# DLRM tower: embedding gathers, pairwise kernel products and a three-layer MLP

A Trainium2 kernel in raw Bass, and a series of changes to it. Each change is traced through the code, then its result is given.

Eight tiles of 256 samples are run; in each, gpsimd gathers the embedding rows of 16 phases (two fields per phase) into eight `stage` slots, and the tensor engine transposes them. The scalar and vector engines split every embedding and every kernel piece into an upper part and a remainder, so that the fp32r matmuls of `form` keep all four products. For each of 64 items the tensor engine forms kernel products in two `t_ps` slots, the vector engine multiplies them by `e_t`, and a selector matmul sums them into `z_ps`. The 31 kernel pieces are staged only in the first tile, through rotating buffers, and the MLP of every tile but the last runs inside the next. The tensor, vector, scalar and sync engines walk the same items, gpsimd walks the phases, and cumulative semaphores order buffer reuse.

## The inputs

The reference program's inputs, by name, type and shape:

~~~text
dense_ctx: float32 [2048, 16]
ids: int32 [2048, 32]
tbl_0: float32 [1250, 64]
tbl_1: float32 [1250, 64]
tbl_2: float32 [1000, 64]
tbl_3: float32 [12500, 64]
tbl_4: float32 [125000, 64]
tbl_5: float32 [1250, 64]
tbl_6: float32 [1000, 64]
tbl_7: float32 [1250, 64]
tbl_8: float32 [1250, 64]
tbl_9: float32 [125000, 64]
tbl_10: float32 [1000, 64]
tbl_11: float32 [12500, 64]
tbl_12: float32 [1000, 64]
tbl_13: float32 [1000, 64]
tbl_14: float32 [125000, 64]
tbl_15: float32 [1000, 64]
tbl_16: float32 [1000, 64]
tbl_17: float32 [12500, 64]
tbl_18: float32 [1250, 64]
tbl_19: float32 [1000, 64]
tbl_20: float32 [12500, 64]
tbl_21: float32 [1000, 64]
tbl_22: float32 [1250, 64]
tbl_23: float32 [1000, 64]
tbl_24: float32 [1000, 64]
tbl_25: float32 [1000, 64]
tbl_26: float32 [1250, 64]
tbl_27: float32 [1250, 64]
tbl_28: float32 [12500, 64]
tbl_29: float32 [12500, 64]
tbl_30: float32 [1000, 64]
tbl_31: float32 [1000, 64]
W_top1: float32 [512, 512]
b_top1: float32 [512]
W_top2: float32 [512, 256]
b_top2: float32 [256]
W_top3: float32 [256, 1]
L0_rec_kernel: float32 [64, 496, 64]
~~~

## The kernel

This version passes the check below.

~~~python
from contextlib import ExitStack
import numpy as np
import concourse.bass as bass
from concourse import mybir
F32 = mybir.dt.float32
F32R = mybir.dt.float32r
I32 = mybir.dt.int32
U32 = mybir.dt.uint32
ALU = mybir.AluOpType
ACT = mybir.ActivationFunctionType
BATCH, FIELDS, DIM, DENSE = 2048, 32, 64, 16
H1, H2 = 512, 256
PAIRS = FIELDS * (FIELDS - 1) // 2
PHASES = FIELDS // 2
N = 256
SUBS = N // 128
TILES = BATCH // N
K_COLS = PAIRS * DIM
PIECE = 1024
PIECES = K_COLS // PIECE
K_LOADS = (PIECES + 1) // 2
Z_BLOCKS = (PAIRS + DENSE) // 128
H1_BLOCKS, H2_BLOCKS = H1 // 128, H2 // 128
MLP_STEPS = H1_BLOCKS + H2_BLOCKS + 1
MLP_AT = {n + 1: n for n in range(MLP_STEPS)}
STAGE_SLOTS = 8
MOVING_SLOTS = 4
T_SLOTS = 2
PROD_SLOTS = 4
SUM_LAG = 3
K_SLOTS = 5
def plan():
    k_order, at = [], {}
    for m in range(PHASES):
        at[(2 * m, 2 * m + 1)] = len(k_order) * DIM
        k_order.append((2 * m, 2 * m + 1))
        for k in ([m - 1] if m % 2 else []) + list(range(m - m % 2)):
            for c in (2 * m, 2 * m + 1):
                for r in (2 * k, 2 * k + 1):
                    at[(r, c)] = len(k_order) * DIM
                    k_order.append((r, c))
    items = []
    for m in range(PHASES):
        if m % 2:
            chunks = [(at[(2 * m - 2, c)], 2 * DIM, c) for c in (2 * m, 2 * m + 1)]
            chunks += [(at[(2 * n, 2 * n + 1)], DIM, 2 * n + 1) for n in (m - 1, m)]
            items.append({"m": m, "k": m - 1, "tail": m // 2, "chunks": chunks})
        for k in range(0, m - 1, 2):
            chunks = [(at[(2 * kk, c)], 2 * DIM, c) for kk in (k, k + 1) for c in (2 * m, 2 * m + 1)]
            items.append({"m": m, "k": k, "tail": None, "chunks": chunks})
    def pair_row(r, c):
        return r * (FIELDS - 1) - r * (r - 1) // 2 + c - r - 1
    z_rows = [None] * (PAIRS + DENSE)
    per_block = len(items) // Z_BLOCKS
    for i, item in enumerate(items):
        for q, (_, columns, c) in enumerate(item["chunks"]):
            row = 128 * (i // per_block) + 32 * q + 2 * (i % per_block)
            if columns == DIM:
                z_rows[row] = pair_row(c - 1, c)
                z_rows[row + 1] = PAIRS + 2 * item["tail"] + q - 2
            else:
                k = item["k"] + (q // 2 if item["tail"] is None else 0)
                z_rows[row] = pair_row(2 * k, c)
                z_rows[row + 1] = pair_row(2 * k + 1, c)
    assert sorted(z_rows) == list(range(PAIRS + DENSE))
    return [pair_row(r, c) for r, c in k_order], items, z_rows
HALVES = (slice(0, 64), slice(64, 128))
K_ORDER, ITEM_LIST, Z_ROWS = plan()
ITEMS = len(ITEM_LIST)
ITEMS_PER_BLOCK = ITEMS // Z_BLOCKS
FIRST_ITEM = [next(i for i, x in enumerate(ITEM_LIST) if x["m"] >= m) for m in range(PHASES)]
LAST_ITEM = [max(i for i, x in enumerate(ITEM_LIST) if m in {c // 2 for _, _, c in x["chunks"]})
             for m in range(PHASES)]
LAST_USE = [max(i for i, x in enumerate(ITEM_LIST) if k in (x["k"], x["k"] + 1))
            for k in range(PHASES)]
TAIL_ITEM = [i for i, x in enumerate(ITEM_LIST) if x["tail"] is not None]
EARLY = 4
PREPARE = {i: [] for i in range(ITEMS + 1)}
for _p in range(EARLY, PHASES):
    PREPARE[max(LAST_ITEM[_p - MOVING_SLOTS] + 1, FIRST_ITEM[_p] - 6, _p - 3)].append((0, _p))
for _p in range(EARLY - 1):
    PREPARE[FIRST_ITEM[PHASES - 1] + 2 + _p].append((1, _p))
PREPARE[ITEMS].append((1, EARLY - 1))
FIRST_EARLY = 2
PREPARE_FIRST = {i: [x for x in PREPARE[i] if x[0]] for i in range(ITEMS + 1)}
for _p in range(FIRST_EARLY, PHASES):
    PREPARE_FIRST[max(LAST_ITEM[_p - MOVING_SLOTS] + 1 if _p >= MOVING_SLOTS else 0,
                      FIRST_ITEM[_p] - min(6, max(0, _p - 6)))].insert(0, (0, _p))
def last_piece(i):
    return max(col + width - 1 for col, width, _ in ITEM_LIST[i]["chunks"]) // PIECE
K_LEAD = 8
K_AHEAD = 3
K_EARLY = {-2: 5, -1: 3, 0: 1, FIRST_ITEM[2]: 2, FIRST_ITEM[3]: 2, FIRST_ITEM[4]: 1,
           FIRST_ITEM[5]: 1, FIRST_ITEM[6]: 1, FIRST_ITEM[7]: 1}
K_LOWER_AT = {i: [] for i in range(-2, ITEMS)}
_place = [i for i, n in K_EARLY.items() for _ in range(n)]
for _piece in range(len(_place), PIECES):
    _first = next(i for i in range(ITEMS) if last_piece(i) >= _piece)
    _place.append(max(_place[-1], _first - K_LEAD))
K_UPPER_AT = {i: [] for i in range(-2, ITEMS)}
for _piece in range(PIECES):
    K_LOWER_AT[_place[_piece]].append(_piece)
    K_UPPER_AT[_place[max(0, _piece - K_AHEAD)]].append(_piece)
def wait_count(engine, semaphore, count):
    if isinstance(count, int) and count <= 0:
        return
    engine.wait_ge(semaphore, count)
def dlrm_tower(nc, ids, tables, kernel, w1, b1, w2, b2, w3, dense, sel_in, ident_in, y_out):
    ctx = ExitStack()
    with ctx:
        def sb(name, shape, dt=F32):
            return ctx.enter_context(nc.sbuf_tensor(name, shape, dt))
        def sem(name):
            return ctx.enter_context(nc.semaphore(name))
        k_halves = sb("k_halves", [128, K_COLS], F32R)
        stage = sb("stage", [128, STAGE_SLOTS, SUBS, 2 * DIM])
        e_t = sb("e_t", [128, PHASES, N])
        moving = sb("moving", [128, MOVING_SLOTS, 2, 2, N], F32R)
        prod = sb("prod", [128, PROD_SLOTS, 4, N])
        k_raw = sb("k_raw", [128, K_SLOTS - 1, PIECE])
        w1_sb = k_raw[:, 0:2, :].rearrange("p a (b n) -> p (a b) n", n=H1)
        w2_sb = k_raw[:, 2].rearrange("p (b n) -> p b n", n=H2)
        z_sb = sb("z_sb", [128, Z_BLOCKS, N])
        h1_sb = sb("h1_sb", [128, H1_BLOCKS, N])
        k_slot = [k_raw[:, s, :] for s in range(K_SLOTS - 1)] + [h1_sb[:].rearrange("p b n -> p (b n)")]
        y_sb = h1_sb[0:1, 0, :]
        h2_sb = sb("h2_sb", [128, H2_BLOCKS, N])
        w3_sb = sb("w3_sb", [128, H2_BLOCKS])
        b1_sb = sb("b1_sb", [128, H1_BLOCKS])
        b2_sb = sb("b2_sb", [128, H2_BLOCKS])
        sel = sb("sel", [128, 62])
        ident = sb("ident", [128, 128])
        idx = sb("idx", [128, 2, 32], I32)
        t_ps = ctx.enter_context(nc.psum_tensor("t_ps", [128, T_SLOTS, 4, N], F32))
        z_ps = ctx.enter_context(nc.psum_tensor("z_ps", [128, 2, 512], F32))
        e_ps = ctx.enter_context(nc.psum_tensor("e_ps", [128, 512], F32))
        mlp_ps = ctx.enter_context(nc.psum_tensor("mlp_ps", [128, 512], F32))
        ident_loaded = sem("ident_loaded")
        sel_loaded = sem("sel_loaded")
        mlp_weights_loaded = sem("mlp_weights_loaded")
        k_loaded = [sem(f"k_loaded{s}") for s in range(K_SLOTS)]
        k_rounded = sem("k_rounded")
        k_prepared = sem("k_prepared")
        idx_loaded = [sem(f"idx_loaded{h}") for h in range(2)]
        gathered = [sem(f"gathered{s}") for s in range(STAGE_SLOTS)]
        transposed = sem("transposed")
        upper_ready = sem("upper_ready")
        lower_ready = sem("lower_ready")
        moving_ready = sem("moving_ready")
        dense_loaded = [sem(f"dense_loaded{s}") for s in range(2)]
        half_formed = sem("half_formed")
        half_multiplied = sem("half_multiplied")
        item_summed = sem("item_summed")
        z_stored = sem("z_stored")
        mlp_formed = sem("mlp_formed")
        mlp_stored = sem("mlp_stored")
        y_written = sem("y_written")
        slots_granted = sem("slots_granted")
        def all_tiles(engine, tile):
            tile(0, True, False)
            with engine.Fori(1, TILES - 1) as t:
                tile(t, False, False)
            tile(TILES - 1, False, True)
        block = ctx.enter_context(nc.Block())
        @block.gpsimd
        def _(pool):
            half_pairs = PHASES // 2
            def load_idx(t, half):
                for s in range(STAGE_SLOTS):
                    wait_count(pool, gathered[s], (t * 2 + half - 1) * 64)
                pool.dma_start(idx[:, half, :], ids[t, half]).then_inc(idx_loaded[half], 16)
            def tile(t, first, last):
                for p in range(PHASES):
                    half = p // half_pairs
                    if p % half_pairs == 0:
                        pool.wait_ge(idx_loaded[half], (t + 1) * 16)
                    wait_count(pool, transposed, t * PHASES + p - STAGE_SLOTS + 1)
                    pool.sem_inc(slots_granted, 1)
                    for field in range(2):
                        for sub in range(SUBS):
                            column = (p % half_pairs) * 4 + 2 * field + sub
                            pool.indirect_dma_start(
                                stage[:, p % STAGE_SLOTS, sub, field * DIM:(field + 1) * DIM], None,
                                tables[2 * p + field],
                                bass.IndirectOffsetOnAxis(
                                    ap=idx[:, half, column:column + 1].bitcast(U32), axis=0),
                            ).then_inc(gathered[p % STAGE_SLOTS], 16)
                    if p == half_pairs - 1:
                        load_idx(t, 1)
                    if p == PHASES - 1 and not last:
                        load_idx(t + 1, 0)
            load_idx(0, 0)
            all_tiles(pool, tile)
        @block.sync
        def _(sp):
            def load_k(load):
                if load >= K_SLOTS:
                    sp.wait_ge(k_prepared, 2 * (load - K_SLOTS + 1))
                partitions = 128 if 2 * load + 1 < PIECES else 64
                sp.dma_start(k_slot[load % K_SLOTS][0:partitions], kernel[load, 0:partitions]
                             ).then_inc(k_loaded[load % K_SLOTS], 16)
            def after_piece(piece):
                if piece % 2 and piece // 2 + K_SLOTS < K_LOADS:
                    load_k(piece // 2 + K_SLOTS)
                if piece == PIECES - 1:
                    sp.wait_ge(k_prepared, PIECES)
                    for to, source in ((w1_sb, w1), (w2_sb, w2), (w3_sb[:], w3), (b1_sb[:], b1),
                                       (b2_sb[:], b2)):
                        sp.dma_start(to, source).then_inc(mlp_weights_loaded, 16)
            def load_dense(t, tail):
                i = TAIL_ITEM[tail]
                wait_count(sp, item_summed, t * ITEMS + i - PROD_SLOTS + 1)
                sp.dma_start(prod[DIM:DIM + 1, i % PROD_SLOTS, 2:4, :], dense[t, tail]
                             ).then_inc(dense_loaded[tail % 2], 16)
            def tile(t, first, last):
                for i in range(ITEMS):
                    if first:
                        for piece in K_LOWER_AT[i]:
                            after_piece(piece)
                    if i + 1 in TAIL_ITEM:
                        load_dense(t, TAIL_ITEM.index(i + 1))
                if not last:
                    load_dense(t + 1, 0)
            sp.dma_start(ident[:], ident_in).then_inc(ident_loaded, 16)
            load_k(0)
            load_k(1)
            sp.dma_start(sel[:], sel_in).then_inc(sel_loaded, 16)
            for load in range(2, K_SLOTS):
                load_k(load)
            load_dense(0, 0)
            for piece in K_LOWER_AT[-2] + K_LOWER_AT[-1]:
                after_piece(piece)
            all_tiles(sp, tile)
        @block.tensor
        def _(pe):
            def transpose_pair(t, p):
                g = t * PHASES + p
                uses = 2 * t + p // STAGE_SLOTS + 1
                pe.wait_ge(gathered[p % STAGE_SLOTS], uses * 64)
                wait_count(pe, upper_ready, g)
                for sub in range(SUBS):
                    last = nc.tensor.transpose(e_ps[:, sub * 128:(sub + 1) * 128],
                                               stage[:, p % STAGE_SLOTS, sub, :], ident[:])
                last.then_inc(transposed, 1)
            def form(t, i, first):
                item = ITEM_LIST[i]
                if first:
                    pe.wait_ge(k_prepared, last_piece(i) + 1)
                pe.wait_ge(moving_ready, t * PHASES + item["m"] + 1)
                for q, (col, width, c) in enumerate(item["chunks"]):
                    if q % 2 == 0:
                        wait_count(pe, half_multiplied, 2 * (t * ITEMS + i - T_SLOTS) + q // 2 + 1)
                    for half in range(2):
                        last = nc.tensor.matmul(
                            t_ps[0:width, i % T_SLOTS, q, :], k_halves[:, col:col + width],
                            moving[:, (c // 2) % MOVING_SLOTS, c % 2, half, :],
                            start=(half == 0), stop=(half == 1))
                    if q % 2:
                        last.then_inc(half_formed, 1)
            def sum_item(t, i):
                item = ITEM_LIST[i]
                blk, s = divmod(i, ITEMS_PER_BLOCK)
                pe.wait_ge(half_multiplied, 2 * (t * ITEMS + i + 1))
                if item["tail"] is not None:
                    tail = item["tail"]
                    pe.wait_ge(dense_loaded[tail % 2], (t * (len(TAIL_ITEM) // 2) + tail // 2 + 1) * 16)
                if s == 0:
                    wait_count(pe, z_stored, t * Z_BLOCKS + blk - 1)
                for q, (_, width, _) in enumerate(item["chunks"]):
                    rows = 128 if width == 2 * DIM else DIM + 1
                    last = nc.tensor.matmul(
                        z_ps[32 * q:32 * q + 32, blk % 2, 0:N], sel[0:rows, 30 - 2 * s:62 - 2 * s],
                        prod[0:rows, i % PROD_SLOTS, q, :],
                        start=(s == 0), stop=(s == ITEMS_PER_BLOCK - 1))
                last.then_inc(item_summed, 1)
            def sum_two(t, i, first):
                if i >= 0:
                    sum_item(t, i)
                    sum_item(t, i + 1)
                elif not first:
                    sum_item(t - 1, ITEMS + i)
                    sum_item(t - 1, ITEMS + i + 1)
            def mlp_step(t, n):
                if n == 0:
                    pe.wait_ge(mlp_weights_loaded, 5 * 16)
                    pe.wait_ge(z_stored, (t + 1) * Z_BLOCKS)
                else:
                    pe.wait_ge(mlp_stored, t * MLP_STEPS + n)
                if n < H1_BLOCKS:
                    out, source, blocks = mlp_ps[:, 0:N], z_sb, Z_BLOCKS
                    weights = w1_sb[:, :, n * 128:(n + 1) * 128]
                elif n < MLP_STEPS - 1:
                    j = n - H1_BLOCKS
                    out, source, blocks = mlp_ps[:, 0:N], h1_sb, H1_BLOCKS
                    weights = w2_sb[:, :, j * 128:(j + 1) * 128]
                else:
                    out, source, blocks = mlp_ps[0:1, 0:N], h2_sb, H2_BLOCKS
                    weights = w3_sb[:].unsqueeze(2)
                for b in range(blocks):
                    last = nc.tensor.matmul(out, weights[:, b, :], source[:, b, :], start=(b == 0),
                                            stop=(b == blocks - 1))
                last.then_inc(mlp_formed, 1)
            def tile(t, first, last):
                for i in range(ITEMS + 1):
                    for ahead, p in (PREPARE_FIRST if first else PREPARE)[i]:
                        if not (last and ahead):
                            transpose_pair(t + ahead, p)
                    if i < ITEMS:
                        form(t, i, first)
                        if i == 0:
                            sum_two(t, -2, first)
                        elif i % 2 and i > 1:
                            sum_two(t, i - SUM_LAG, first)
                        if i in MLP_AT and not first:
                            mlp_step(t - 1, MLP_AT[i])
            pe.wait_ge(ident_loaded, 16)
            for p in range(FIRST_EARLY):
                transpose_pair(0, p)
            pe.wait_ge(sel_loaded, 16)
            all_tiles(pe, tile)
            sum_two(TILES, -2, False)
            for n in range(MLP_STEPS):
                mlp_step(TILES - 1, n)
        @block.vector
        def _(dve):
            def k_lower(piece):
                dve.wait_ge(k_rounded, piece + 1)
                here, there = HALVES[piece % 2], HALVES[1 - piece % 2]
                cols = slice(piece * PIECE, (piece + 1) * PIECE)
                nc.vector.tensor_tensor(k_halves[there, cols], k_slot[piece // 2 % K_SLOTS][here],
                                        k_halves[here, cols], ALU.subtract).then_inc(k_prepared, 1)
            def e_lower(t, p):
                dve.wait_ge(upper_ready, t * PHASES + p + 1)
                for field, here in enumerate(HALVES):
                    done = nc.vector.tensor_tensor(
                        moving[here, p % MOVING_SLOTS, field, 1, :], e_t[here, p, :],
                        moving[here, p % MOVING_SLOTS, field, 0, :], ALU.subtract)
                done.then_inc(lower_ready, 1)
            def multiply(t, i):
                item = ITEM_LIST[i]
                k, slot, target = item["k"], i % T_SLOTS, prod[:, i % PROD_SLOTS]
                wait_count(dve, item_summed, t * ITEMS + i - PROD_SLOTS + 1)
                for h in range(2):
                    dve.wait_ge(half_formed, 2 * (t * ITEMS + i) + h + 1)
                    if h == 0 or item["tail"] is None:
                        nc.vector.tensor_tensor(
                            target[:, 2 * h:2 * h + 2, :], t_ps[:, slot, 2 * h:2 * h + 2, :],
                            e_t[:, k + h:k + h + 1, :].to_broadcast([128, 2, N]), ALU.mult
                        ).then_inc(half_multiplied, 1)
                    else:
                        nc.vector.tensor_tensor(
                            target[0:DIM, 2:4, :], t_ps[0:DIM, slot, 2:4, :], e_t[0:DIM, k:k + 2, :],
                            ALU.mult).then_inc(half_multiplied, 1)
            def prepare(t, i, first, last):
                for ahead, p in (PREPARE_FIRST if first else PREPARE)[i]:
                    if not (last and ahead):
                        e_lower(t + ahead, p)
            def tile(t, first, last):
                for i in range(ITEMS):
                    if first:
                        prepare(t, i, first, last)
                        for piece in K_LOWER_AT[i]:
                            k_lower(piece)
                    multiply(t, i)
                    if not first:
                        prepare(t, i, first, last)
                prepare(t, ITEMS, first, last)
            for p in range(FIRST_EARLY):
                for piece in K_LOWER_AT[p - FIRST_EARLY]:
                    k_lower(piece)
                e_lower(0, p)
            all_tiles(dve, tile)
        @block.scalar
        def _(act):
            def k_upper(piece):
                load = piece // 2
                act.wait_ge(k_loaded[load % K_SLOTS], (load // K_SLOTS + 1) * 16)
                here = HALVES[piece % 2]
                nc.scalar.copy(k_halves[here, piece * PIECE:(piece + 1) * PIECE],
                               k_slot[load % K_SLOTS][here]).then_inc(k_rounded, 1)
            def e_upper(t, p):
                act.wait_ge(transposed, t * PHASES + p + 1)
                if not isinstance(t, int) or t > 0:
                    act.wait_ge(half_multiplied, 2 * ((t - 1) * ITEMS + LAST_USE[p] + 1))
                nc.scalar.copy(e_t[:, p, :], e_ps[:, 0:N])
                before = t if p >= MOVING_SLOTS else t - 1
                wait_count(act, half_formed, 2 * (before * ITEMS + LAST_ITEM[p - MOVING_SLOTS] + 1))
                for field, here in enumerate(HALVES):
                    done = nc.scalar.copy(moving[here, p % MOVING_SLOTS, field, 0, :],
                                          e_ps[here, 0:N])
                done.then_inc(upper_ready, 1)
            def e_across(t, p):
                act.wait_ge(lower_ready, t * PHASES + p + 1)
                for field, here in enumerate(HALVES):
                    done = nc.scalar.copy(moving[HALVES[1 - field], p % MOVING_SLOTS, field],
                                          moving[here, p % MOVING_SLOTS, field])
                done.then_inc(moving_ready, 1)
            def store_z(t, blk):
                act.wait_ge(item_summed, t * ITEMS + (blk + 1) * ITEMS_PER_BLOCK)
                nc.scalar.copy(z_sb[:, blk, :], z_ps[:, blk % 2, 0:N]).then_inc(z_stored, 1)
            def mlp_step(t, n):
                act.wait_ge(mlp_formed, t * MLP_STEPS + n + 1)
                if n < H1_BLOCKS:
                    nc.scalar.activation(h1_sb[:, n, :], mlp_ps[:, 0:N], ACT.Relu,
                                         bias=b1_sb[:, n:n + 1]).then_inc(mlp_stored, 1)
                elif n < MLP_STEPS - 1:
                    j = n - H1_BLOCKS
                    nc.scalar.activation(h2_sb[:, j, :], mlp_ps[:, 0:N], ACT.Relu,
                                         bias=b2_sb[:, j:j + 1]).then_inc(mlp_stored, 1)
                else:
                    nc.scalar.copy(y_sb, mlp_ps[0:1, 0:N]).then_inc(mlp_stored, 1)
                    act.wait_ge(mlp_stored, (t + 1) * MLP_STEPS)
                    act.dma_start(y_out[t], y_sb).then_inc(y_written, 16)
            def tile(t, first, last):
                for i in range(ITEMS + 1):
                    for ahead, p in (PREPARE_FIRST if first else PREPARE)[i]:
                        if not (last and ahead):
                            e_upper(t + ahead, p)
                            e_across(t + ahead, p)
                    if first and i < ITEMS:
                        for piece in K_UPPER_AT[i]:
                            k_upper(piece)
                    blk, s = divmod(i - SUM_LAG + 1, ITEMS_PER_BLOCK)
                    if s == 0 and blk > 0:
                        store_z(t, blk - 1)
                    if i == 0 and not first:
                        store_z(t - 1, Z_BLOCKS - 1)
                    if i in MLP_AT and not first:
                        mlp_step(t - 1, MLP_AT[i])
                if not first:
                    act.wait_ge(y_written, t * 16)
            for p in range(FIRST_EARLY):
                for piece in K_UPPER_AT[p - FIRST_EARLY]:
                    k_upper(piece)
                e_upper(0, p)
                e_across(0, p)
            all_tiles(act, tile)
            store_z(TILES - 1, Z_BLOCKS - 1)
            for n in range(MLP_STEPS):
                mlp_step(TILES - 1, n)
            act.wait_ge(y_written, TILES * 16)
def kernel(**inputs):
    import concourse.bacc as bacc
    from concourse.bass_utils import run_bass_kernel_spmd
    nc = bacc.Bacc("TRN2", target_bir_lowering=False, num_devices=1)
    arrays = {}
    def give(name, array):
        array = np.ascontiguousarray(array)
        arrays[name] = array
        return nc.dram_tensor(name, array.shape, mybir.dt.from_np(array.dtype),
                              kind="ExternalInput").ap()
    ids = np.asarray(inputs["ids"]).reshape(TILES, SUBS, 128, 2, PHASES // 2, 2)
    ids = give("ids_in", ids.transpose(0, 3, 2, 4, 5, 1).reshape(TILES, 2, 128, 32))
    tables = [give(f"table_{f}", inputs[f"tbl_{f}"]) for f in range(FIELDS)]
    k = np.asarray(inputs["L0_rec_kernel"])[:, K_ORDER, :].reshape(DIM, PIECES, PIECE)
    k = np.concatenate([k, k[:, :2 * K_LOADS - PIECES]], axis=1).transpose(1, 0, 2)
    k = give("kernel_in", k.reshape(K_LOADS, 2 * DIM, PIECE))
    w1 = give("w1_in", np.asarray(inputs["W_top1"])[Z_ROWS].reshape(Z_BLOCKS, 128, H1).transpose(1, 0, 2))
    b1 = give("b1_in", np.asarray(inputs["b_top1"]).reshape(H1_BLOCKS, 128).T)
    w2 = give("w2_in", np.asarray(inputs["W_top2"]).reshape(H1_BLOCKS, 128, H2).transpose(1, 0, 2))
    b2 = give("b2_in", np.asarray(inputs["b_top2"]).reshape(H2_BLOCKS, 128).T)
    w3 = give("w3_in", np.asarray(inputs["W_top3"]).reshape(H2_BLOCKS, 128).T)
    dense = np.asarray(inputs["dense_ctx"]).reshape(TILES, N, DENSE // 2, 2)
    dense = give("dense_in", dense.transpose(0, 2, 3, 1).reshape(TILES, DENSE // 2, 1, 2, N))
    sel = np.zeros((128, 62), np.float32)
    sel[0:64, 30] = 1.0
    sel[64:128, 31] = 1.0
    sel = give("sel_in", sel)
    ident = give("ident_in", np.eye(128, dtype=np.float32))
    y = nc.dram_tensor("y_out", (TILES, 1, N), F32, kind="ExternalOutput").ap()
    dlrm_tower(nc, ids, tables, k, w1, b1, w2, b2, w3, dense, sel, ident, y)
    result = run_bass_kernel_spmd(nc, [arrays], core_ids=[0])
    return result.results[0]["y_out"].reshape(BATCH, 1)
~~~

## The check

Each version is built for the chip and then run in the instruction-level simulator with its race detector on. The run must end, and the outputs must be finite and agree with the reference within bounds. A version can fail by a data race (a PSUM bank conflict among them), a semaphore race, a deadlock, NaN or inf, wrong values, a read of memory that it has not written, or a refusal by the build. The simulator fills memory that was never written with NaN and refuses most reads of bytes that still belong to an earlier tile.

## Change 1, to the kernel above

~~~diff
--- before.py
+++ after.py
@@ -142,6 +142,7 @@
         k_rounded = sem("k_rounded")
         k_prepared = sem("k_prepared")
         idx_loaded = [sem(f"idx_loaded{h}") for h in range(2)]
+        first_idx_loaded = sem("first_idx_loaded")
         gathered = [sem(f"gathered{s}") for s in range(STAGE_SLOTS)]
         transposed = sem("transposed")
         upper_ready = sem("upper_ready")
@@ -173,7 +174,10 @@
                 for p in range(PHASES):
                     half = p // half_pairs
                     if p % half_pairs == 0:
-                        pool.wait_ge(idx_loaded[half], (t + 1) * 16)
+                        if first and half == 0:
+                            pool.wait_ge(first_idx_loaded, 16)
+                        else:
+                            pool.wait_ge(idx_loaded[half], (t + half) * 16)
                     wait_count(pool, transposed, t * PHASES + p - STAGE_SLOTS + 1)
                     pool.sem_inc(slots_granted, 1)
                     for field in range(2):
@@ -189,7 +193,6 @@
                         load_idx(t, 1)
                     if p == PHASES - 1 and not last:
                         load_idx(t + 1, 0)
-            load_idx(0, 0)
             all_tiles(pool, tile)
         @block.sync
         def _(sp):
@@ -429,6 +432,7 @@
                         mlp_step(t - 1, MLP_AT[i])
                 if not first:
                     act.wait_ge(y_written, t * 16)
+            act.dma_start(idx[:, 0, :], ids[0, 0]).then_inc(first_idx_loaded, 16)
             for p in range(FIRST_EARLY):
                 for piece in K_UPPER_AT[p - FIRST_EARLY]:
                     k_upper(piece)
~~~

The load of tile 0's first indices into `idx[:, 0, :]` moves from gpsimd to the scalar queue, with its own semaphore `first_idx_loaded`, and the `idx_loaded` waits become `(t + half) * 16`. Two things are to be checked: whether each `idx_loaded[half]` wait counts exactly the loads up to the one its gathers read, and whether `load_idx(1, 0)` overwrites `idx[:, 0, :]` only after tile 0's gathers have read it.

In tile 0 the first eight phases wait on `pool.wait_ge(first_idx_loaded, 16)`. Those 16 come from the one scalar-queue DMA, which is issued before any scalar wait. With `load_idx(0, 0)` gone, `idx_loaded[0]` is raised by `load_idx(t, 0)` for t from 1 to 7: t loads when tile t reads, and the wait is `(t + 0) * 16`. `idx_loaded[1]` is raised from `load_idx(0, 1)` on: t + 1 loads against `(t + 1) * 16`. Each wait equals every increment issued so far, so none passes on a partial load.

`load_idx(1, 0)` follows phase 15 of tile 0 and waits for `gathered[s]` to reach (2 + 0 - 1) * 64 = 64 on all eight slots. Phases 0 to 7 raise their slots by 2 fields * 2 subs * 16 = 64. Phase p + 8 cannot supply those counts, because it waits for `transposed` to reach p + 1, and that transpose waits for 64 itself. All readers of `idx[:, 0, :]` have finished. The scalar DMA's write was awaited earlier on gpsimd, so the second write is ordered after the first.

Verdict: it passes the check.

Result: the version passed the check.

## Change 2, to the kernel above

~~~diff
--- before.py
+++ after.py
@@ -85,10 +85,10 @@
 PREPARE_FIRST = {i: [x for x in PREPARE[i] if x[0]] for i in range(ITEMS + 1)}
 for _p in range(FIRST_EARLY, PHASES):
     PREPARE_FIRST[max(LAST_ITEM[_p - MOVING_SLOTS] + 1 if _p >= MOVING_SLOTS else 0,
-                      FIRST_ITEM[_p] - min(6, max(0, _p - 6)))].insert(0, (0, _p))
+                      FIRST_ITEM[_p] - min(6, _p // 2))].insert(0, (0, _p))
 def last_piece(i):
     return max(col + width - 1 for col, width, _ in ITEM_LIST[i]["chunks"]) // PIECE
-K_LEAD = 8
+K_LEAD = 14
 K_AHEAD = 3
 K_EARLY = {-2: 5, -1: 3, 0: 1, FIRST_ITEM[2]: 2, FIRST_ITEM[3]: 2, FIRST_ITEM[4]: 1,
            FIRST_ITEM[5]: 1, FIRST_ITEM[6]: 1, FIRST_ITEM[7]: 1}
~~~

In the first tile most phases are prepared at earlier items through `PREPARE_FIRST`, and `K_LEAD` rises from 8 to 14. Two things are to be checked: whether `PREPARE_FIRST` keeps phases in ascending order, each entering `moving` only after the last `form` that reads its slot, and whether `load_k`, `k_upper` and `k_lower` never wait in a circle over the `K_SLOTS` buffers with the longer lead.

`FIRST_ITEM` for phases 2 to 15 is 1, 2, 4, 6, 9, 12, 16, 20, 25, 30, 36, 42, 49, 56. Subtracting `min(6, _p // 2)` gives items 0, 1, 2, 4, 6, 9, 12, 16, 20, 25, 30, 36, 43, 50. No two coincide, so `insert(0, ...)` cannot reverse a pair, and the next tile's phases follow at 58, 59, 60 and 64. The last readers of the slots that phases 4 to 15 reuse are items 0, 0, 2, 3, 6, 8, 12, 15, 20, 24, 30, 35. Every one precedes its phase's place, so the `half_formed` wait in `e_upper` counts items already issued.

Pieces 17 to 30 now sit at items 21, 23, and so on up to 48, never descending and 14 items ahead of need. `k_upper(x)` stands at `_place[x - 3]` and needs load L = x // 2. For L of 5 or more, `load_k` waits for pieces up to 2L - 9, which is at most x - 9, at least six pieces before that place. Each such `k_lower` waits only for its own earlier `k_upper`. The chain descends to loads 0 to 4, which wait for nothing.

Verdict: it passes the check.

Result: the version passed the check.

## Change 3, to the kernel above

~~~diff
--- before.py
+++ after.py
@@ -88,10 +88,9 @@
                       FIRST_ITEM[_p] - min(6, max(0, _p - 6)))].insert(0, (0, _p))
 def last_piece(i):
     return max(col + width - 1 for col, width, _ in ITEM_LIST[i]["chunks"]) // PIECE
-K_LEAD = 8
-K_AHEAD = 3
-K_EARLY = {-2: 5, -1: 3, 0: 1, FIRST_ITEM[2]: 2, FIRST_ITEM[3]: 2, FIRST_ITEM[4]: 1,
-           FIRST_ITEM[5]: 1, FIRST_ITEM[6]: 1, FIRST_ITEM[7]: 1}
+K_LEAD = 10
+K_AHEAD = 2
+K_EARLY = {-2: 2, -1: 3, 0: 2, 1: 2, 3: 1, 5: 1}
 K_LOWER_AT = {i: [] for i in range(-2, ITEMS)}
 _place = [i for i, n in K_EARLY.items() for _ in range(n)]
 for _piece in range(len(_place), PIECES):
@@ -101,6 +100,10 @@
 for _piece in range(PIECES):
     K_LOWER_AT[_place[_piece]].append(_piece)
     K_UPPER_AT[_place[max(0, _piece - K_AHEAD)]].append(_piece)
+POOL_PIECES = {8 + n: piece for n, piece in enumerate(range(12, PIECES, 3))}
+def prepared_by(engine, piece):
+    pool = sum(p <= piece for p in POOL_PIECES.values())
+    return pool if engine == "pool" else piece + 1 - pool
 def wait_count(engine, semaphore, count):
     if isinstance(count, int) and count <= 0:
         return
~~~

The placement of K pieces in the first tile changes through `K_LEAD`, `K_AHEAD` and `K_EARLY`, and `POOL_PIECES` and `prepared_by` are defined. Two things are to be checked: whether every piece that `form` awaits on `k_prepared` has its `k_lower` placed no later than that item, and whether `k_upper`, running two pieces ahead, always finds its load issued by `load_k` without a circular wait.

Pieces 0 to 10 are placed at items -2, -2, -1, -1, -1, 0, 0, 1, 1, 3 and 5. The first items whose `last_piece` reaches them are 0, 2, 4, 6, 8, 10, 13, 15, 16, 18 and 21. Piece 11 is first needed by item 23 and placed at 13; the rest keep the same lead of 10, up to piece 30, needed by item 62 and placed at 52. On the vector engine `k_lower` stands before `multiply` within an item. Each count that `form` awaits on `k_prepared` is therefore supplied by lowers that stand before the multiply of that item.

`k_upper(x)` stands at `_place[x - 2]` and reads load L = x // 2. For L of 5 or more, `load_k` is issued from `after_piece(2L - 9)` and waits for `k_prepared` of 2L - 8. Piece 10 needs load 5, which waits for pieces 0 and 1, lowered at item -2, while its `k_upper` is at item 1. Piece 30 needs load 15, which waits for pieces up to 21, lowered by item 33, while its `k_upper` is at item 48. The required lowers always belong to pieces at least seven before x - 2, so no wait closes on itself.

Verdict: it passes the check.

Result: the version passed the check.

## Change 4, on top of change 1

~~~diff
--- before.py
+++ after.py
@@ -79,16 +79,18 @@
 for _p in range(EARLY, PHASES):
     PREPARE[max(LAST_ITEM[_p - MOVING_SLOTS] + 1, FIRST_ITEM[_p] - 6, _p - 3)].append((0, _p))
 for _p in range(EARLY - 1):
-    PREPARE[FIRST_ITEM[PHASES - 1] + 2 + _p].append((1, _p))
+    PREPARE[FIRST_ITEM[PHASES - 1] + 2 + 2 * _p].append((1, _p))
 PREPARE[ITEMS].append((1, EARLY - 1))
 FIRST_EARLY = 2
-PREPARE_FIRST = {i: [x for x in PREPARE[i] if x[0]] for i in range(ITEMS + 1)}
+PREPARE_FIRST = {i: [] for i in range(ITEMS + 1)}
 for _p in range(FIRST_EARLY, PHASES):
     PREPARE_FIRST[max(LAST_ITEM[_p - MOVING_SLOTS] + 1 if _p >= MOVING_SLOTS else 0,
-                      FIRST_ITEM[_p] - min(6, max(0, _p - 6)))].insert(0, (0, _p))
+                      FIRST_ITEM[_p] - min(6, _p // 2))].append((0, _p))
+for _i in PREPARE:
+    PREPARE_FIRST[_i] += [x for x in PREPARE[_i] if x[0]]
 def last_piece(i):
     return max(col + width - 1 for col, width, _ in ITEM_LIST[i]["chunks"]) // PIECE
-K_LEAD = 8
+K_LEAD = 14
 K_AHEAD = 3
 K_EARLY = {-2: 5, -1: 3, 0: 1, FIRST_ITEM[2]: 2, FIRST_ITEM[3]: 2, FIRST_ITEM[4]: 1,
            FIRST_ITEM[5]: 1, FIRST_ITEM[6]: 1, FIRST_ITEM[7]: 1}
@@ -193,6 +195,7 @@
                         load_idx(t, 1)
                     if p == PHASES - 1 and not last:
                         load_idx(t + 1, 0)
+            load_idx(0, 0)
             all_tiles(pool, tile)
         @block.sync
         def _(sp):
~~~

First-tile and next-tile preparation are rescheduled, `K_LEAD` becomes 14, and gpsimd issues `load_idx(0, 0)` before `all_tiles` beside the scalar queue's load. Two things are to be checked: whether every `first_idx_loaded` and `idx_loaded[0]` wait covers all writes to `idx[:, 0, :]` that its gathers depend on, and whether `PREPARE_FIRST` lists phases in the order the cumulative semaphores count.

The scalar queue issues `act.dma_start(idx[:, 0, :], ids[0, 0])` before its first wait and raises `first_idx_loaded`. On gpsimd, the restored `load_idx(0, 0)` stands before `all_tiles`. Its wait count is (0 - 1) * 64 = -64, which `wait_count` drops, so a second DMA into the same `idx[:, 0, :]` starts at once. The wait for `first_idx_loaded` comes only later, inside `tile`. The Trainium skill's DMA page states that only a waited completion semaphore orders two DMAs, and neither write waits for the other: a data race on `idx`.

Both copies read `ids[0, 0]`, so this overlap alone would leave the same bytes on a chip. A second fault would not: `idx_loaded[0]` now holds t + 1 loads by tile t, yet the wait is `(t + half) * 16`, so tile 1's gathers pass on tile 0's load. The opening writes meet first.

`PREPARE_FIRST` is in order, with phases 2 to 15 at the distinct ascending items 0, 1, 2, 4, 6, 9, 12, 16, 20, 25, 30, 36, 43, 50, then the next tile at 58, 60, 62, 64. The unordered double write decides.

Verdict: it fails with a data race.

Result: the version failed with a data race.

~~~text
RaceCondition: Single-core race (core 0)
WRITE(idx) without proper synchronization with prior op WRITE(idx) that updates first_idx_loaded to 16, but this WRITE only waited on first_idx_loaded >= 0. Both are SDMA packets (numbered per (queue, engine) ring, over the whole run, in the order their producers registered them): prior is packets on HWDGE queue of Activation (qActDynamicHW) engines 0,1,2,3,4,5,6,7,8,9,10,11,12,13,14,15 (#0 on engine 0); current is packets on SWDGE queue 0 (qPoolDynamic) engines 0,1,2,3,4,5,6,7,8,9,10,11,12,13,14,15 (#0 on engine 0): different DMA queues, and nothing but a waited semaphore orders packets acros [cut]
[cut]
~~~

## Change 5, on top of change 3

~~~diff
--- before.py
+++ after.py
@@ -28,7 +28,7 @@
 T_SLOTS = 2
 PROD_SLOTS = 4
 SUM_LAG = 3
-K_SLOTS = 5
+K_SLOTS = 3
 def plan():
     k_order, at = [], {}
     for m in range(PHASES):
@@ -120,12 +120,11 @@
         e_t = sb("e_t", [128, PHASES, N])
         moving = sb("moving", [128, MOVING_SLOTS, 2, 2, N], F32R)
         prod = sb("prod", [128, PROD_SLOTS, 4, N])
-        k_raw = sb("k_raw", [128, K_SLOTS - 1, PIECE])
+        k_raw = sb("k_raw", [128, K_SLOTS, PIECE])
         w1_sb = k_raw[:, 0:2, :].rearrange("p a (b n) -> p (a b) n", n=H1)
-        w2_sb = k_raw[:, 2].rearrange("p (b n) -> p b n", n=H2)
+        w2_sb = k_raw[:, 2, :].rearrange("p (b n) -> p b n", n=H2)
         z_sb = sb("z_sb", [128, Z_BLOCKS, N])
         h1_sb = sb("h1_sb", [128, H1_BLOCKS, N])
-        k_slot = [k_raw[:, s, :] for s in range(K_SLOTS - 1)] + [h1_sb[:].rearrange("p b n -> p (b n)")]
         y_sb = h1_sb[0:1, 0, :]
         h2_sb = sb("h2_sb", [128, H2_BLOCKS, N])
         w3_sb = sb("w3_sb", [128, H2_BLOCKS])
@@ -143,7 +142,8 @@
         mlp_weights_loaded = sem("mlp_weights_loaded")
         k_loaded = [sem(f"k_loaded{s}") for s in range(K_SLOTS)]
         k_rounded = sem("k_rounded")
-        k_prepared = sem("k_prepared")
+        k_prepared = {
+            "dve": sem("k_prepared_dve"), "pool": sem("k_prepared_pool")}
         idx_loaded = [sem(f"idx_loaded{h}") for h in range(2)]
         gathered = [sem(f"gathered{s}") for s in range(STAGE_SLOTS)]
         transposed = sem("transposed")
@@ -164,6 +164,15 @@
             with engine.Fori(1, TILES - 1) as t:
                 tile(t, False, False)
             tile(TILES - 1, False, True)
+        def wait_for_k(engine, piece):
+            for by in k_prepared:
+                wait_count(engine, k_prepared[by], prepared_by(by, piece))
+        def k_lower(engine, tensor_tensor, by, piece):
+            engine.wait_ge(k_rounded, piece + 1)
+            here, there = HALVES[piece % 2], HALVES[1 - piece % 2]
+            cols = slice(piece * PIECE, (piece + 1) * PIECE)
+            tensor_tensor(k_halves[there, cols], k_raw[here, piece // 2 % K_SLOTS, :],
+                          k_halves[here, cols], ALU.subtract).then_inc(k_prepared[by], 1)
         block = ctx.enter_context(nc.Block())
         @block.gpsimd
         def _(pool):
@@ -190,6 +199,9 @@
                             ).then_inc(gathered[p % STAGE_SLOTS], 16)
                     if p == half_pairs - 1:
                         load_idx(t, 1)
+                    if first and p in POOL_PIECES:
+                        k_lower(pool, nc.gpsimd.tensor_tensor, "pool", POOL_PIECES[p])
+                        pool.wait_ge(k_prepared["pool"], prepared_by("pool", POOL_PIECES[p]))
                     if p == PHASES - 1 and not last:
                         load_idx(t + 1, 0)
             load_idx(0, 0)
@@ -198,15 +210,15 @@
         def _(sp):
             def load_k(load):
                 if load >= K_SLOTS:
-                    sp.wait_ge(k_prepared, 2 * (load - K_SLOTS + 1))
+                    wait_for_k(sp, 2 * (load - K_SLOTS) + 1)
                 partitions = 128 if 2 * load + 1 < PIECES else 64
-                sp.dma_start(k_slot[load % K_SLOTS][0:partitions], kernel[load, 0:partitions]
+                sp.dma_start(k_raw[0:partitions, load % K_SLOTS, :], kernel[load, 0:partitions]
                              ).then_inc(k_loaded[load % K_SLOTS], 16)
             def after_piece(piece):
                 if piece % 2 and piece // 2 + K_SLOTS < K_LOADS:
                     load_k(piece // 2 + K_SLOTS)
                 if piece == PIECES - 1:
-                    sp.wait_ge(k_prepared, PIECES)
+                    wait_for_k(sp, piece)
                     for to, source in ((w1_sb, w1), (w2_sb, w2), (w3_sb[:], w3), (b1_sb[:], b1),
                                        (b2_sb[:], b2)):
                         sp.dma_start(to, source).then_inc(mlp_weights_loaded, 16)
@@ -228,8 +240,7 @@
             load_k(0)
             load_k(1)
             sp.dma_start(sel[:], sel_in).then_inc(sel_loaded, 16)
-            for load in range(2, K_SLOTS):
-                load_k(load)
+            load_k(2)
             load_dense(0, 0)
             for piece in K_LOWER_AT[-2] + K_LOWER_AT[-1]:
                 after_piece(piece)
@@ -248,7 +259,7 @@
             def form(t, i, first):
                 item = ITEM_LIST[i]
                 if first:
-                    pe.wait_ge(k_prepared, last_piece(i) + 1)
+                    wait_for_k(pe, last_piece(i))
                 pe.wait_ge(moving_ready, t * PHASES + item["m"] + 1)
                 for q, (col, width, c) in enumerate(item["chunks"]):
                     if q % 2 == 0:
@@ -326,12 +337,6 @@
                 mlp_step(TILES - 1, n)
         @block.vector
         def _(dve):
-            def k_lower(piece):
-                dve.wait_ge(k_rounded, piece + 1)
-                here, there = HALVES[piece % 2], HALVES[1 - piece % 2]
-                cols = slice(piece * PIECE, (piece + 1) * PIECE)
-                nc.vector.tensor_tensor(k_halves[there, cols], k_slot[piece // 2 % K_SLOTS][here],
-                                        k_halves[here, cols], ALU.subtract).then_inc(k_prepared, 1)
             def e_lower(t, p):
                 dve.wait_ge(upper_ready, t * PHASES + p + 1)
                 for field, here in enumerate(HALVES):
@@ -362,15 +367,17 @@
                 for i in range(ITEMS):
                     if first:
                         prepare(t, i, first, last)
+                    multiply(t, i)
+                    if first:
                         for piece in K_LOWER_AT[i]:
-                            k_lower(piece)
-                    multiply(t, i)
-                    if not first:
+                            if piece not in POOL_PIECES.values():
+                                k_lower(dve, nc.vector.tensor_tensor, "dve", piece)
+                    else:
                         prepare(t, i, first, last)
                 prepare(t, ITEMS, first, last)
             for p in range(FIRST_EARLY):
                 for piece in K_LOWER_AT[p - FIRST_EARLY]:
-                    k_lower(piece)
+                    k_lower(dve, nc.vector.tensor_tensor, "dve", piece)
                 e_lower(0, p)
             all_tiles(dve, tile)
         @block.scalar
@@ -380,7 +387,7 @@
                 act.wait_ge(k_loaded[load % K_SLOTS], (load // K_SLOTS + 1) * 16)
                 here = HALVES[piece % 2]
                 nc.scalar.copy(k_halves[here, piece * PIECE:(piece + 1) * PIECE],
-                               k_slot[load % K_SLOTS][here]).then_inc(k_rounded, 1)
+                               k_raw[here, load % K_SLOTS, :]).then_inc(k_rounded, 1)
             def e_upper(t, p):
                 act.wait_ge(transposed, t * PHASES + p + 1)
                 if not isinstance(t, int) or t > 0:
~~~

K staging shrinks to three `k_raw` slots, gpsimd takes the `k_lower` of `POOL_PIECES`, `k_prepared` splits by engine, and DVE's first-tile `k_lower` follows `multiply`. Two things are to be checked: whether gpsimd's wait on `k_rounded` never holds back gathers that the scalar engine's progress to that piece needs, and whether `wait_for_k` covers every piece before `form` reads `k_halves` or `load_k` refills a slot.

gpsimd lowers pieces 12, 15, 18, 21, 24, 27 and 30 after the gathers of phases 8 to 14, so each `k_rounded` wait stands in front of the gathers of phases 9 to 15. With `K_AHEAD = 2` those pieces' `k_upper` calls fall at items 5, 17, 23, 29, 35, 41 and 48. Phases 9 to 15 are prepared at items 17, 21, 25, 30, 36, 43 and 50. The scalar engine rounds each piece before it reaches the phase whose gathers are held back. Those `k_upper` calls need loads whose slots depend on the lowering of pieces at least five lower, which stands at an earlier item on DVE or earlier in gpsimd's own queue, so the wait always clears.

`prepared_by` gives gpsimd the number of its pieces up to the argument and gives DVE the remainder. Each engine lowers in ascending order and its queue is FIFO, so both counts together cover every piece; for piece 30 they are 7 and 24. `form` awaits `last_piece(i)`, always placed on an earlier item, so lowering after `multiply` holds nothing up. `load_k(L)` awaits piece 2(L - 3) + 1, the second piece of the load that held slot L % 3, so both readers of that slot have finished.

Verdict: it passes the check.

Result: the version passed the check.

## Change 6, on top of change 1

~~~diff
--- before.py
+++ after.py
@@ -79,16 +79,18 @@
 for _p in range(EARLY, PHASES):
     PREPARE[max(LAST_ITEM[_p - MOVING_SLOTS] + 1, FIRST_ITEM[_p] - 6, _p - 3)].append((0, _p))
 for _p in range(EARLY - 1):
-    PREPARE[FIRST_ITEM[PHASES - 1] + 2 + _p].append((1, _p))
+    PREPARE[FIRST_ITEM[PHASES - 1] + 2 + 2 * _p].append((1, _p))
 PREPARE[ITEMS].append((1, EARLY - 1))
 FIRST_EARLY = 2
-PREPARE_FIRST = {i: [x for x in PREPARE[i] if x[0]] for i in range(ITEMS + 1)}
+PREPARE_FIRST = {i: [] for i in range(ITEMS + 1)}
 for _p in range(FIRST_EARLY, PHASES):
     PREPARE_FIRST[max(LAST_ITEM[_p - MOVING_SLOTS] + 1 if _p >= MOVING_SLOTS else 0,
-                      FIRST_ITEM[_p] - min(6, max(0, _p - 6)))].insert(0, (0, _p))
+                      FIRST_ITEM[_p] - min(6, _p // 2))].append((0, _p))
+for _i in PREPARE:
+    PREPARE_FIRST[_i] += [x for x in PREPARE[_i] if x[0]]
 def last_piece(i):
     return max(col + width - 1 for col, width, _ in ITEM_LIST[i]["chunks"]) // PIECE
-K_LEAD = 8
+K_LEAD = 14
 K_AHEAD = 3
 K_EARLY = {-2: 5, -1: 3, 0: 1, FIRST_ITEM[2]: 2, FIRST_ITEM[3]: 2, FIRST_ITEM[4]: 1,
            FIRST_ITEM[5]: 1, FIRST_ITEM[6]: 1, FIRST_ITEM[7]: 1}
~~~

Next-tile preparations move two items apart, first-tile phases are prepared earlier and appended before them in `PREPARE_FIRST`, and `K_LEAD` becomes 14. Two things are to be checked: whether phases stay in ascending order and each `moving` slot and `e_t` row is released before `e_upper` rewrites it, and whether `load_k`, `k_upper` and `k_lower` make progress over the `K_SLOTS` buffers with the longer lead.

First-tile phases 2 to 15 fall at items 0, 1, 2, 4, 6, 9, 12, 16, 20, 25, 30, 36, 43 and 50, and the next tile's phases 0 to 3 at 58, 60, 62 and 64, one per item and ascending. The `moving` slots that phases 4 to 15 reuse were last read at items 0, 0, 2, 3, 6, 8, 12, 15, 20, 24, 30 and 35, each before the new place, and `e_upper` waits on `half_formed` for exactly those. For the next tile it waits on `half_multiplied` through items 57, 57, 58, 58, the last readers of `e_t` rows 0 to 3, and on `half_formed` through 42, 48, 56, 63. Each precedes its own phase's place at 58, 60, 62 or 64.

With `K_LEAD = 14` pieces 17 to 30 stand at items 21 to 48 in ascending order. Load L of 5 or more waits for pieces up to 2L - 9. Piece 20, for example, needs load 10, which waits for pieces up to 11, lowered by item 2; its `k_upper` stands at `_place[17]` = 21. The gap is always at least six pieces, and loads 0 to 4 wait for nothing, so the refills progress.

Verdict: it passes the check.

Result: the version passed the check.

## Change 7, on top of change 5

~~~diff
--- before.py
+++ after.py
@@ -28,7 +28,7 @@
 T_SLOTS = 2
 PROD_SLOTS = 4
 SUM_LAG = 3
-K_SLOTS = 3
+K_SLOTS = 5
 def plan():
     k_order, at = [], {}
     for m in range(PHASES):
~~~

`K_SLOTS` goes from 3 to 5, which resizes `k_raw` and `k_loaded` and changes the load numbers that `after_piece` passes to `load_k`. Two things are to be checked: whether the SBUF tensors fit within a partition with `k_raw` at five slots, and whether the opening `load_k` calls and `after_piece` together issue every load that `k_upper` waits for on `k_loaded`.

Per partition, `k_halves` takes 126,976 bytes, `stage` 8,192, and `e_t`, `moving` and `prod` 16,384 each. `k_raw` is `[128, K_SLOTS, PIECE]`, so five slots take 20,480, and `z_sb` adds 4,096: 208,896 bytes before `h1_sb`. The Trainium skill's SBUF page puts about 208 KiB, or 212,992 bytes, within reach after the DMA scratch. `h1_sb` needs another 4,096 and would bring the sum to 212,992, every byte of that rounded figure. `h2_sb`, the biases, `w3_sb`, `sel`, `ident` and `idx` want 3,096 more, a total of 216,088. At three slots the total was 207,896. The space therefore runs out at `h1_sb` or at the tensors allocated just after it.

The load sequence holds a second fault. The opening calls issue loads 0, 1 and 2, while `after_piece(1)` calls `load_k(0 + 5)`. Loads 3 and 4 are issued by neither. `k_upper(6)` waits on `k_loaded[3]`, which only load 8 would raise first; that load waits for pieces up to 7, piece 6 among them, a closed circle. Allocation comes while the program is being built, so the build refuses before any such wait is run.

Verdict: the build refuses it.

Result: the version was refused by the build.

~~~text
AssertionError: ran out of SBUF while allocating tensor h1_sb (dt.float32[128, 4, 256]); need 4096B, have 3936B (base=225408, top=229344)
  line 481, in kernel: dlrm_tower(nc, ids, tables, k, w1, b1, w2, b2, w3, dense, sel, ident, y)
  line 127, in dlrm_tower: h1_sb = sb("h1_sb", [128, H1_BLOCKS, N])
  line 115, in sb: return ctx.enter_context(nc.sbuf_tensor(name, shape, dt))
~~~
